# Two-layer graph kernel: gating of the near-block loads, placement of the layer-norm square roots on ScalarE, and evacuation of the last propagation chunk

A Trainium2 kernel in raw Bass, reviewed for correctness before it was run.

## The reference

~~~python
import numpy as np
import jax
import jax.numpy as jnp
def _softmax(x, axis=-1):
    return jax.nn.softmax(x, axis=axis)
def _gelu(x):
    return jax.nn.gelu(x, approximate=True)
def _silu(x):
    return jax.nn.silu(x)
def _sigmoid(x):
    return jax.nn.sigmoid(x)
def _layernorm(x, axis=-1, eps=1e-05):
    m = jnp.mean(x, axis=axis, keepdims=True)
    v = jnp.var(x, axis=axis, keepdims=True)
    return (x - m) / jnp.sqrt(v + eps)
def _scatter_add(tgt, idx, src, axis=0):
    return tgt.at[idx].add(src)
def _segment_sum(src, seg, n):
    return jax.ops.segment_sum(src, seg, n)
kernel_name = 'mk_adj_preln_d2_adj_r2_9c2e24'
def setup_inputs(seed: int=0):
    np.random.seed(seed)
    _w = jnp.asarray
    def _rec_inputs():
        import jax
        import jax.numpy as jnp
        _gk = jax.random.key(seed)
        x = -0.0005207 + 1.001 * jax.random.normal(jax.random.fold_in(_gk, 1), (4096, 128), jnp.float32)
        _w = (1.0 + jnp.arange(4096, dtype=jnp.float32)) ** (-0.5)
        _w = _w / _w.mean()
        _pij = jnp.clip(0.00390625 * _w[:, None] * _w[None, :], 0.0, 1.0)
        _a = jax.random.uniform(jax.random.fold_in(_gk, 2), (4096, 4096)) < _pij
        _a = jnp.logical_or(_a, jnp.eye(4096, dtype=bool))
        _af = _a.astype(jnp.float32)
        _af = _af * jax.random.uniform(jax.random.fold_in(_gk, 3), (4096, 4096), jnp.float32, 0.05, 1)
        adj = _af
        return (x, adj)
    x, adj = _rec_inputs()
    def _L0_gnn_setup():
        import jax, jax.numpy as jnp
        import numpy as np
        N = 4096
        D_IN = 128
        D_OUT = 128
        key = jax.random.key(seed)
        k1, k2, k3 = jax.random.split(key, 3)
        input = jax.random.normal(k1, (N, D_IN), dtype=jnp.float32)
        adjacencyMatrix = jax.random.uniform(k2, (N, N), dtype=jnp.float32)
        W = jax.random.normal(k3, (D_OUT, D_IN), dtype=jnp.float32) * (1.0 / np.sqrt(D_IN))
        return {'input': input, 'adjacencyMatrix': adjacencyMatrix, 'W': W}
    _L0_gnn_all = _L0_gnn_setup()
    _L0_gnn_in = {k: v for k, v in _L0_gnn_all.items() if k in ('W',)}
    del _L0_gnn_all
    def _L1_gnn_setup():
        import jax, jax.numpy as jnp
        import numpy as np
        N = 10000
        D = 128
        F = 128
        K = F // 8
        key = jax.random.key(seed)
        k1, k2, k3, k4, k5 = jax.random.split(key, 5)
        h = jax.random.normal(k1, (N, D), dtype=jnp.float32)
        adj = jax.random.uniform(k2, (N, N), dtype=jnp.float32)
        W1 = jax.random.normal(k3, (D, K), dtype=jnp.float32) * 0.05
        W2 = jax.random.normal(k4, (K, D, F), dtype=jnp.float32) * 0.05
        b = jax.random.normal(k5, (K, F), dtype=jnp.float32) * 0.05
        return {'h': h, 'adj': adj, 'W1': W1, 'W2': W2, 'b': b}
    _L1_gnn_all = _L1_gnn_setup()
    _L1_gnn_in = {k: v for k, v in _L1_gnn_all.items() if k in ('W1', 'W2', 'b')}
    del _L1_gnn_all
    return {'x': x, 'adj': adj, 'L0_gnn_W': _L0_gnn_in['W'], 'L1_gnn_W1': _L1_gnn_in['W1'], 'L1_gnn_W2': _L1_gnn_in['W2'], 'L1_gnn_b': _L1_gnn_in['b']}
def reference(x, adj, L0_gnn_W, L1_gnn_W1, L1_gnn_W2, L1_gnn_b):
    import jax
    import jax.numpy as jnp
    def _L0_gnn_ref(input, adjacencyMatrix, W):
        import jax, jax.numpy as jnp
        import numpy as np
        N = 4096
        D_IN = 128
        D_OUT = 128
        d_inv_sqrt = jnp.sum(adjacencyMatrix, axis=1) ** (-0.5)
        A_norm = adjacencyMatrix * d_inv_sqrt[:, None] * d_inv_sqrt[None, :]
        h = A_norm @ input
        return h @ W.T
    def _L1_gnn_ref(h, adj, W1, W2, b):
        import jax, jax.numpy as jnp
        import numpy as np
        N = 10000
        D = 128
        F = 128
        K = F // 8
        node = h @ W1
        hw = jnp.einsum('nc,kcf->nkf', h, W2)
        x = jnp.einsum('nk,nkf->nf', node, hw)
        x = adj @ x
        x = x + node @ b
        return jax.nn.relu(x)
    h = jnp.maximum(_layernorm(x, axis=-1), 0.0)
    x = x + _L0_gnn_ref(h, adj, L0_gnn_W)
    h = jnp.maximum(_layernorm(x, axis=-1), 0.0)
    x = x + _L1_gnn_ref(h, adj, L1_gnn_W1, L1_gnn_W2, L1_gnn_b)
    return x
_drawn_inputs = setup_inputs
def setup_inputs(seed=0):
    import zlib
    import numpy as np
    out = dict(_drawn_inputs(seed))
    spreads = {}
    factors = {}
    for name, (base, spread) in spreads.items():
        noise = np.random.default_rng([zlib.crc32(name.encode()), seed]).standard_normal(out[name].shape)
        drawn = base * np.exp(spread * noise) if base else spread * noise
        out[name] = jnp.asarray(drawn.astype(out[name].dtype))
    for name, factor in factors.items():
        out[name] = (out[name] * factor).astype(out[name].dtype)
    return out
~~~

## The kernel before

This version failed with a semaphore race:

~~~text
SemaphoreRace: SP (I-60) increments semaphore 106:near_landed0 from 16 to 32 and is not ordered after DVE (I-1405)'s wait for it >= 16, which can be met by SP (I-52) (incremented it to 16) and also by this update: on hardware the wait may pass after either.
~~~

~~~python
from contextlib import ExitStack
import concourse.bass as bass
from concourse import mybir
P = 128
ALU = mybir.AluOpType
ACT = mybir.ActivationFunctionType
F32 = mybir.dt.float32
F32R = mybir.dt.float32r
class Steps:
    def __init__(self, sem, base=0):
        self.sem, self.base, self.n = sem, base, 0
    def inc(self, instruction):
        instruction.then_inc(self.sem, 1)
        self.n += 1
    def wait(self, eng):
        eng.wait_ge(self.sem, self.base + self.n)
def two_graph_layers(nc, x_in, adj, adj_t, w_t, w1, w2, b, out):
    N, F = x_in.shape
    K = w1.shape[1]
    T = N // P
    CH = 512
    NC = N // CH
    G = CH // P
    R = 8
    RS = 4
    W = 6
    KQ = CH // F
    Q = K // KQ
    UJ = 4
    NU = T // UJ
    EPS = 1e-5
    X_LOTS = [(0, 4), (4, 16), (16, T)]
    assert F == P and NC == 8 and NU == 8 and T % R == 0
    with ExitStack() as ctx:
        def sb(name, shape, dtype=F32):
            return ctx.enter_context(nc.sbuf_tensor(name, shape, dtype))
        def sem(name):
            return ctx.enter_context(nc.semaphore(name))
        def alloc(stack, name, shape, dtype=F32):
            return stack.enter_context(nc.sbuf_tensor(name, shape, dtype))
        xs = sb("xs", [P, N])
        tail_sum = sb("tail_sum", [P, CH])
        near = sb("near", [P, 2, P])
        part_blk = sb("part_blk", [P, 2, P])
        feat = sb("feat", [P, 2, F])
        w_ts = sb("w_ts", [P, F])
        w1_raw = sb("w1_raw", [P, K])
        bs = sb("bs", [K, F])
        ident = sb("ident", [P, P])
        ones = sb("ones", [P, 2])
        eps = sb("eps", [P, 1])
        zero = sb("zero", [P, 1])
        stats = sb("stats", [P, T, 6])
        tmp = sb("tmp", [P, 5, T])
        ln = sb("ln", [P, T, 2])
        natsum = sb("natsum", [P, T])
        rows = sb("rows", [P, T])
        root = sb("root", [P, T])
        dnew = sb("dnew", [P, 2])
        deg = sb("deg", [P, T])
        coef = sb("coef", [P, 2, 2])
        ln2 = sb("ln2", [P, G, 2])
        node = sb("node", [P, 2, G * K])
        act2 = sb("act2", [P, 2, CH])
        w1_hi = sb("w1_hi", [P, P], F32R)
        w1_lo = sb("w1_lo", [P, P], F32R)
        far_w = (T - W) * P
        with ExitStack() as early:
            far = alloc(early, "far", [P, 2, far_w])
            ring = alloc(early, "ring", [P, R, N])
            part = alloc(early, "part", [P, N])
        with ExitStack() as early:
            w2_hi = alloc(early, "w2_hi", [P, K * F], F32R)
            w2_lo = alloc(early, "w2_lo", [P, K * F], F32R)
            prods = alloc(early, "prods", [P, G, 2 * KQ * F])
            prop_g = alloc(early, "prop_g", [P, CH])
            h2 = alloc(early, "h2", [P, CH])
            h2_hi = alloc(early, "h2_hi", [P, 2, CH], F32R)
            h2_lo = alloc(early, "h2_lo", [P, 2, CH], F32R)
        w2_raw = prods[:, 0:2, :].rearrange("p t n -> p (t n)")
        adj_hi = sb("adj_hi", [P, 2, UJ * CH], F32R)
        adj_lo = sb("adj_lo", [P, 2, UJ * CH], F32R)
        stage_2 = 2 * K * F + 6 * CH + 2 * G * KQ * F
        sb("rest_of_stage_2_buffers", [P, stage_2 - 4 * UJ * CH])
        prop_t = sb("prop_t", [P, N])
        node_t = prop_t[0:K, :]
        units = sb("units", [P, NU * UJ * CH])
        unit = [units[:, s * UJ * CH:(s + 1) * UJ * CH] for s in range(NU)]
        accs = sb("accs", [P, G, KQ * F])
        mixed_hi = sb("mixed_hi", [P, N], F32R)
        mixed_lo = sb("mixed_lo", [P, N], F32R)
        assert 3 * K * F <= 2 * far_w
        ps = [ctx.enter_context(nc.psum_tensor(f"ps{i}", [P, CH], F32)) for i in range(8)]
        tail, psrow = ps[7], ps[7][:, 0:1]
        total = [ps[NC - 2 - c] for c in range(NC - 1)]
        ps_y, ps_node = ps[6], ps[6]
        ps_t, ps_node_t = ps[7], ps[7]
        def mix_bank(q, t):
            return ps[q + 2 * (t % 2)] if q >= 2 else ps[q]
        def scalar_banks(t):
            return [0] if t == 0 else [0, 1]
        s_x = [sem(f"x_landed{i}") for i in range(len(X_LOTS))]
        s_w = sem("weights_landed")
        s_far = [sem(f"far_landed{i}") for i in range(2)]
        s_near = [sem(f"near_landed{i}") for i in range(2)]
        s_ring = [sem(f"strip_landed{i}") for i in range(RS)]
        s_unit = [sem(f"unit_landed{i}") for i in range(NU)]
        s_const = sem("constants_set")
        s_natsum = sem("natural_part_summed")
        s_part = sem("part_block_ready")
        s_strip_read = sem("strip_read_by_vector")
        s_tail = sem("tail_product_ready")
        s_tail_added = sem("tail_added")
        s_rowps = sem("rowsum_in_psum")
        s_rows = sem("rowsum_ready")
        s_root = sem("root_ready")
        s_coef = sem("coefficients_ready")
        s_feat = sem("features_ready")
        s_step = sem("step_multiplied")
        s_done = sem("chunk_complete")
        s_v = sem("vector_steps")
        s_var = sem("variance_ready")
        s_std = sem("std_ready")
        s_evac = sem("propagated_out_of_psum_by_scalar")
        s_evacv = sem("propagated_out_of_psum_by_vector")
        s_pg = sem("propagated_group_copied")
        s_y = sem("y_ready")
        s_x1 = sem("x1_ready")
        s_passed = sem("scalar_wait_passed")
        s_var2 = sem("variance2_ready")
        s_std2 = sem("std2_ready")
        s_ln2 = sem("ln2_ready")
        s_h2 = sem("h2_ready")
        s_tr = sem("h2_transposed")
        s_h2t = sem("h2t_copied")
        s_nodeps = sem("node_in_psum")
        s_node = sem("node_copied")
        s_node_t = sem("node_t_copied")
        s_prod = sem("mix_products_ready")
        s_bank = [sem(f"mix_bank_read{q}") for q in range(Q)]
        s_pool = sem("pool_steps")
        s_sum = sem("tile_sums_read")
        s_mixed = sem("mixed_ready")
        s_w_split = sem("weights_hi_ready")
        s_w_lo = sem("weights_lo_ready")
        s_h2t_lo = sem("h2t_lo_ready")
        s_hi = sem("unit_hi_ready")
        s_lo = sem("unit_lo_ready")
        s_pass = sem("pool_wait_passed")
        s_um = sem("unit_multiplied")
        s_relu = sem("chunk_activated")
        s_back = sem("chunk_transposed_back")
        s_res = sem("chunk_result_ready")
        s_out = sem("result_stored")
        block = ctx.enter_context(nc.Block())
        adj_u = adj_t.rearrange("(u j p) i -> u p j i", j=UJ, p=P)
        def tile(buf, t):
            return buf[:, t * P:(t + 1) * P]
        def near_of(k):
            return min(W, T - k)
        def near_loads(k):
            first = min(near_of(k), R - k % R)
            return [(k, first)] + ([(k + first, near_of(k) - first)] if first < near_of(k) else [])
        def strip_loads(k):
            left = [(0, k - W + 1)] if k >= W else []
            return left + ([(k + 1, T)] if k + 1 < T else [])
        def landed(loads, k, every):
            return 16 * sum(len(loads(i)) for i in range(k % every, k + 1, every))
        def at(buf, start, size):
            return buf[:, bass.ds(start, size)]
        @block.sync
        def _(sp):
            def load_rows(k):
                if k + W - 1 >= R:
                    sp.wait_ge(s_step, k + W - R)
                    sp.wait_ge(s_strip_read, k + W - R)
                for first, n in near_loads(k):
                    sp.dma_start(ring[:, first % R:first % R + n, k * P:(k + 1) * P],
                                 adj_t[first * P:(first + n) * P, k * P:(k + 1) * P].rearrange(
                                     "(d p) i -> p d i", p=P)).then_inc(s_near[k % 2], 16)
                if k + W < T:
                    if k >= 2:
                        sp.wait_ge(s_natsum, k - 1)
                    sp.dma_start(far[:, k % 2, 0:N - (k + W) * P],
                                 adj[k * P:(k + 1) * P, (k + W) * P:N]).then_inc(s_far[k % 2], 16)
            def load_x(lot):
                a, b = X_LOTS[lot]
                sp.dma_start(xs[:, a * F:b * F].rearrange("p (t f) -> p t f", f=F),
                             x_in[a * P:b * P, :].rearrange("(t p) f -> p t f", p=P)).then_inc(s_x[lot], 16)
            load_rows(0)
            load_x(0)
            for k in range(T):
                for a, b in strip_loads(k):
                    sp.dma_start(ring[:, k % R, a * P:b * P],
                                 adj_t[k * P:(k + 1) * P, a * P:b * P]).then_inc(s_ring[k % RS], 16)
                if k + 1 < T:
                    load_rows(k + 1)
                if k + 1 < len(X_LOTS):
                    load_x(k + 1)
            def load_unit(c, u):
                sp.dma_start(unit[u].rearrange("p (j i) -> p j i", j=UJ),
                             adj_u[u][:, :, bass.ds(c * CH, CH)]).then_inc(s_unit[u], 16)
            sp.wait_ge(s_step, T)
            sp.wait_ge(s_strip_read, T)
            for u in range(NU):
                load_unit(0, u)
            with sp.Fori(1, NC) as c:
                for u in range(NU):
                    sp.wait_ge(s_lo, c * NU + (u + 1 - NU))
                    load_unit(c, u)
            sp.wait_ge(s_out, 16 * NC)
        @block.gpsimd
        def _(pool):
            nc.gpsimd.memset(eps[:, :], EPS).then_inc(s_const, 1)
            nc.gpsimd.memset(zero[:, :], 0.0).then_inc(s_const, 1)
            nc.gpsimd.memset(w1_hi[:, K:P].bitcast(F32), 0.0).then_inc(s_const, 1)
            nc.gpsimd.memset(w1_lo[:, K:P].bitcast(F32), 0.0).then_inc(s_const, 1)
            nc.gpsimd.memset(ones[:, :], 1.0).then_inc(s_const, 1)
            nc.gpsimd.memset(ident[:, :], 0.0).then_inc(s_const, 1)
            pool.wait_ge(s_const, 6)
            nc.gpsimd.affine_select(out=ident[:, :], in_=ident[:, :], compare_op=ALU.not_equal, fill=1.0, base=0,
                                    pattern=[[-1, P]], channel_multiplier=1).then_inc(s_const, 1)
            def merge(g, t, step):
                idx = g * G + t
                p, a = prods[:, t, :], accs[:, t, :]
                pool.wait_ge(s_bank[Q - 1], idx + 1)
                if len(scalar_banks(t)) > 1:
                    pool.wait_ge(s_bank[1], idx + 1)
                    step.inc(nc.gpsimd.tensor_tensor(a, a, p[:, CH:2 * CH], ALU.add))
                    step.wait(pool)
                step.inc(nc.gpsimd.tensor_tensor(a[:, 0:2 * F], a[:, 0:2 * F], a[:, 2 * F:4 * F], ALU.add))
                step.wait(pool)
                step.inc(nc.gpsimd.tensor_tensor(a[:, 0:F], a[:, 0:F], a[:, F:2 * F], ALU.add))
                pool.wait_ge(step.sem, step.base + step.n)
                pool.sem_inc(s_pass, 1)
                dst = bass.ds(g * CH + t * P, P)
                step.inc(nc.gpsimd.tensor_copy(mixed_hi[:, dst], a[:, 0:F]))
                pool.wait_ge(step.sem, step.base + step.n)
                pool.sem_inc(s_pass, 1)
                nc.gpsimd.tensor_tensor(mixed_lo[:, dst], a[:, 0:F], mixed_hi[:, dst].bitcast(F32),
                                        ALU.subtract).then_inc(s_mixed, 1)
            with pool.Fori(0, NC) as g:
                per = sum(2 + len(scalar_banks(t)) for t in range(G))
                step = Steps(s_pool, g * per)
                for t in range(G):
                    merge(g, t, step)
                assert step.n == per
        @block.scalar
        def _(act):
            act.dma_start(w_ts[:, :], w_t).then_inc(s_w, 16)
            act.dma_start(w1_raw[:, :], w1).then_inc(s_w, 16)
            act.dma_start(bs[:, :], b).then_inc(s_w, 16)
            act.wait_ge(s_const, 7)
            def sum_rows(k):
                n = N - (k + W) * P
                act.wait_ge(s_far[k % 2], 16 * (k // 2 + 1))
                nc.scalar.activation(far[:, k % 2, 0:n], far[:, k % 2, 0:n], ACT.Copy,
                                     accum_out=natsum[:, k:k + 1]).then_inc(s_natsum, 1)
            def std_x(lot):
                n = X_LOTS[lot][1] - X_LOTS[lot][0]
                act.wait_ge(s_var, lot + 1)
                nc.scalar.activation(tmp[:, 0, 0:n], tmp[:, 4, 0:n], ACT.Sqrt, bias=zero[:, 0:1]).then_inc(s_std, 1)
            std_x(0)
            sum_rows(0)
            for k in range(T):
                act.wait_ge(s_rows, k + 1)
                nc.scalar.activation(root[:, k:k + 1], rows[:, k:k + 1], ACT.Sqrt,
                                     bias=zero[:, 0:1]).then_inc(s_root, 1)
                act.wait_ge(s_coef, k + 1)
                if k >= 2:
                    act.wait_ge(s_step, k - 1)
                nc.scalar.activation(feat[:, k % 2, :], tile(xs, k), ACT.Relu, scale=coef[:, k % 2, 0:1],
                                     bias=coef[:, k % 2, 1:2]).then_inc(s_feat, 1)
                if k + 1 < len(X_LOTS):
                    std_x(k + 1)
                if k + 1 + W < T:
                    sum_rows(k + 1)
                if k == T - W:
                    act.wait_ge(s_natsum, T - W)
                    act.dma_start(w2_raw.rearrange("c (k f) -> c k f", f=F),
                                  w2.rearrange("k c f -> c k f")).then_inc(s_w, 16)
                if k == T - W + 2:
                    act.wait_ge(s_w, 64)
                    nc.scalar.activation(w2_hi[:, :], w2_raw, ACT.Copy).then_inc(s_w_split, 1)
                    nc.scalar.activation(w1_hi[:, 0:K], w1_raw[:, :], ACT.Copy).then_inc(s_w_split, 1)
            act.wait_ge(s_done, 1)
            nc.scalar.activation(prop_g[:, :], total[0][:, :], ACT.Copy).then_inc(s_pg, 1)
            def leave_psum(c):
                act.wait_ge(s_done, c + 1)
                nc.scalar.activation(prop_t[:, c * CH:(c + 1) * CH], total[c][:, :], ACT.Copy).then_inc(s_evac, 1)
            def pass_wait(semaphore, value):
                act.wait_ge(semaphore, value)
                act.sem_inc(s_passed, 1)
            def copy_group(g):
                pass_wait(s_y, g)
                nc.scalar.activation(prop_g[:, :], at(prop_t, g * CH, CH), ACT.Copy).then_inc(s_pg, 1)
            def std(g):
                act.wait_ge(s_var2, g + 1)
                nc.scalar.activation(tmp[:, 0, 0:G], tmp[:, 4, 0:G], ACT.Sqrt, bias=zero[:, 0:1]).then_inc(s_std2, 1)
            def normed(g, first=False):
                if not first:
                    act.wait_ge(s_tr, g)
                pass_wait(s_ln2, g + 1)
                for t in range(G):
                    nc.scalar.activation(tile(h2, t), at(xs, g * CH + t * P, P), ACT.Relu, scale=ln2[:, t, 0:1],
                                         bias=ln2[:, t, 1:2]).then_inc(s_h2, 1)
            def high_part(g, par, slot_used=True):
                act.wait_ge(s_tr, g + 1)
                if slot_used:
                    act.wait_ge(s_prod, (g - 1) * (Q * G))
                nc.scalar.activation(h2_hi[:, par, :], ps_t[:, :], ACT.Copy).then_inc(s_h2t, 1)
            def copy_node_t(g):
                pass_wait(s_nodeps, g + 1)
                nc.scalar.activation(node_t[:, bass.ds(g * CH, CH)], ps_node_t[0:K, :], ACT.Copy).then_inc(s_node_t, 1)
            def products(g, par, t, first=False):
                idx = g * G + t
                if not first:
                    act.wait_ge(s_mixed, idx - G + 1)
                act.wait_ge(s_node, g + 1)
                for q in scalar_banks(t):
                    act.wait_ge(s_prod, g * (Q * G) + (t * Q + q + 1))
                    for kk in range(KQ):
                        k = q * KQ + kk
                        ins = nc.scalar.activation(prods[:, t, k * F:(k + 1) * F], mix_bank(q, t)[:, kk * F:(kk + 1) * F],
                                                   ACT.Copy, scale=node[:, par, t * K + k:t * K + k + 1])
                    ins.then_inc(s_bank[q], 1)
            def group(g, par, first=False, more=2, slot_used=True):
                if more > 1:
                    copy_group(g + 2)
                products(g, par, 0, first)
                if more > 0:
                    normed(g + 1)
                products(g, par, 1, first)
                if more > 0:
                    high_part(g + 1, 1 - par, slot_used)
                products(g, par, 2, first)
                if more > 1:
                    std(g + 2)
                products(g, par, 3, first)
                if more > 0:
                    copy_node_t(g + 1)
            leave_psum(2)
            leave_psum(4)
            std(0)
            normed(0, first=True)
            act.wait_ge(s_evacv, 1)
            copy_group(1)
            leave_psum(6)
            high_part(0, 0, slot_used=False)
            std(1)
            copy_node_t(0)
            act.wait_ge(s_evac, 3)
            act.wait_ge(s_evacv, 4)
            group(0, 0, first=True, slot_used=False)
            group(1, 1)
            with act.Fori(1, NC // 2 - 1) as it:
                group(it * 2, 0)
                group(it * 2 + 1, 1)
            group(NC - 2, 0, more=1)
            group(NC - 1, 1, more=0)
            act.wait_ge(s_prod, Q * T)
            def activate(c, h):
                act.wait_ge(s_um, c * NU + NU)
                nc.scalar.activation(act2[:, h, :], ps[h][:, :], ACT.Relu).then_inc(s_relu, 1)
            def store(c):
                act.wait_ge(s_res, c + 1)
                act.dma_start(out.rearrange("(t p) f -> p t f", p=P)[:, bass.ds(c * G, G), :],
                              at(xs, c * CH, CH).rearrange("p (t f) -> p t f", f=F)).then_inc(s_out, 16)
            def chunk(c, h, first=False):
                for u in range(NU):
                    if not (first and u < 2):
                        act.wait_ge(s_um, c * NU + (u - 1))
                    act.wait_ge(s_unit[u], c * 16 + 16)
                    nc.scalar.activation(adj_hi[:, u % 2, :], unit[u], ACT.Copy).then_inc(s_hi, 1)
                    if u == 1 and not first:
                        activate(c - 1, 1 - h)
                    if u == 5 and not first:
                        store(c - 1)
            chunk(0, 0, first=True)
            chunk(1, 1)
            with act.Fori(1, NC // 2) as it:
                chunk(it * 2, 0)
                chunk(it * 2 + 1, 1)
            activate(NC - 1, 1)
            store(NC - 1)
        @block.vector
        def _(dve):
            v = Steps(s_v)
            def then(instruction, step):
                step.inc(instruction)
                step.wait(dve)
            def variance(st, n, step):
                total, gap, sq, var = tmp[:, 1, 0:n], tmp[:, 2, 0:n], tmp[:, 3, 0:n], tmp[:, 4, 0:n]
                step.inc(nc.vector.tensor_tensor(total, st[:, 0:n, 1], st[:, 0:n, 4], ALU.add))
                step.inc(nc.vector.tensor_tensor(gap, st[:, 0:n, 1], st[:, 0:n, 4], ALU.subtract))
                then(nc.vector.tensor_tensor(sq, st[:, 0:n, 2], st[:, 0:n, 5], ALU.add), step)
                then(nc.vector.tensor_scalar(sq, sq, 1.0 / F, EPS, ALU.mult, ALU.add), step)
                then(nc.vector.tensor_tensor(gap, gap, gap, ALU.mult), step)
                return nc.vector.scalar_tensor_tensor(out=var, in0=gap, scalar=0.25, in1=sq, op0=ALU.mult, op1=ALU.add)
            def inverse_root(square, rt, dst, s, step):
                then(nc.vector.reciprocal(dst, rt), step)
                then(nc.vector.tensor_tensor(s, dst, dst, ALU.mult), step)
                then(nc.vector.tensor_tensor(s, s, square, ALU.mult), step)
                then(nc.vector.tensor_scalar(s, s, -0.5, 1.5, ALU.mult, ALU.add), step)
                then(nc.vector.tensor_tensor(dst, dst, s, ALU.mult), step)
            def ln_scales(n, dst, step):
                rstd = tmp[:, 0, 0:n]
                inverse_root(tmp[:, 4, 0:n], tmp[:, 0, 0:n], tmp[:, 2, 0:n], tmp[:, 3, 0:n], step)
                rstd = tmp[:, 2, 0:n]
                step.inc(nc.vector.tensor_copy(dst[:, 0:n, 0], rstd))
                return nc.vector.scalar_tensor_tensor(out=dst[:, 0:n, 1], in0=tmp[:, 1, 0:n], scalar=-0.5, in1=rstd,
                                                      op0=ALU.mult, op1=ALU.mult)
            def norm_x(lot):
                a, b = X_LOTS[lot]
                dve.wait_ge(s_x[lot], 16)
                for t in range(a, b):
                    v.inc(nc.vector.bn_stats(stats[:, t, :], tile(xs, t)))
                v.wait(dve)
                variance(stats[:, a:b, :], b - a, v).then_inc(s_var, 1)
                dve.wait_ge(s_std, lot + 1)
                then(ln_scales(b - a, ln[:, a:b, :], v), v)
            def near_sum(k):
                def block(d):
                    return ring[:, (k + d) % R, k * P:(k + 1) * P]
                dve.wait_ge(s_near[k % 2], landed(near_loads, k, 2))
                terms = [block(d) for d in range(near_of(k))]
                if k >= 1:
                    terms.append(ring[:, (k - 1) % R, k * P:(k + 1) * P])
                if k >= 2:
                    terms.append(tile(part, k))
                if k >= 2:
                    dve.wait_ge(s_rowps, k - 1)
                two, rest = [near[:, 0, :], near[:, 1, :]], terms[4:]
                last = part_blk[:, k % 2, :]
                if len(terms) == 3:
                    then(nc.vector.tensor_tensor(two[0], terms[0], terms[1], ALU.add), v)
                    return nc.vector.tensor_tensor(last, two[0], terms[2], ALU.add)
                for i in range(2):
                    v.inc(nc.vector.tensor_tensor(two[i], terms[2 * i], terms[2 * i + 1], ALU.add))
                for n, term in enumerate(rest):
                    dve.wait_ge(v.sem, v.n - 1)
                    v.inc(nc.vector.tensor_tensor(two[n % 2], two[n % 2], term, ALU.add))
                v.wait(dve)
                return nc.vector.tensor_tensor(last, two[0], two[1], ALU.add)
            def degree(k):
                dve.wait_ge(s_rowps, k + 1)
                if k + W < T:
                    dve.wait_ge(s_natsum, k + 1)
                    nc.vector.tensor_tensor(rows[:, k:k + 1], psrow, natsum[:, k:k + 1], ALU.add).then_inc(s_rows, 1)
                else:
                    nc.vector.tensor_copy(rows[:, k:k + 1], psrow).then_inc(s_rows, 1)
                dve.wait_ge(s_root, k + 1)
                inverse_root(rows[:, k:k + 1], root[:, k:k + 1], deg[:, k:k + 1], dnew[:, 0:1], v)
                if k >= 2:
                    dve.wait_ge(s_feat, k - 1)
                nc.vector.tensor_scalar(coef[:, k % 2, :], ln[:, k, :], deg[:, k:k + 1], None,
                                        ALU.mult).then_inc(s_coef, 1)
            near_sum(0).then_inc(s_part, 1)
            norm_x(0)
            degree(0)
            for k in range(T):
                strip = ring[:, k % R, :]
                dve.wait_ge(s_ring[k % RS], landed(strip_loads, k, RS))
                if k + 1 < T:
                    near_sum(k + 1).then_inc(s_part, 1)
                if k + 2 < T:
                    rest = slice((k + 2) * P, N)
                    if k == 0:
                        v.inc(nc.vector.tensor_copy(part[:, rest], strip[:, rest]))
                    else:
                        v.inc(nc.vector.tensor_tensor(part[:, rest], part[:, rest], strip[:, rest], ALU.add))
                dve.wait_ge(s_tail, k + 1)
                if k == 0:
                    nc.vector.tensor_copy(tail_sum[:, :], tail[:, :]).then_inc(s_tail_added, 1)
                else:
                    dve.wait_ge(s_tail_added, k)
                    nc.vector.tensor_tensor(tail_sum[:, :], tail_sum[:, :], tail[:, :], ALU.add)\
                        .then_inc(s_tail_added, 1)
                v.wait(dve)
                dve.wait_ge(s_part, min(k + 2, T))
                dve.sem_inc(s_strip_read, 1)
                if k + 1 < T:
                    degree(k + 1)
                if k + 1 < len(X_LOTS):
                    norm_x(k + 1)
                if k == T - 2:
                    dve.wait_ge(s_w_split, 2)
                    nc.vector.tensor_tensor(w2_lo[:, :], w2_raw, w2_hi[:, :].bitcast(F32),
                                            ALU.subtract).then_inc(s_w_lo, 1)
                    nc.vector.tensor_tensor(w1_lo[:, 0:K], w1_raw[:, :], w1_hi[:, 0:K].bitcast(F32),
                                            ALU.subtract).then_inc(s_w_lo, 1)
            def leave_psum(c):
                dve.wait_ge(s_done, c + 1)
                nc.vector.tensor_copy(prop_t[:, c * CH:(c + 1) * CH], total[c][:, :]).then_inc(s_evacv, 1)
            dve.wait_ge(s_w_lo, 2)
            leave_psum(1)
            def prep_x1(g, step):
                dve.wait_ge(s_y, g + 1)
                for t in range(G):
                    xt = at(xs, g * CH + t * P, P)
                    step.inc(nc.vector.scalar_tensor_tensor(out=xt, in0=tile(ps_y, t), scalar=at(deg, g * G + t, 1),
                                                            in1=xt, op0=ALU.mult, op1=ALU.add))
                step.wait(dve)
                dve.sem_inc(s_x1, 1)
            def prep_var(g, step):
                for t in range(G):
                    step.inc(nc.vector.bn_stats(stats[:, t, :], at(xs, g * CH + t * P, P)))
                step.wait(dve)
                variance(stats, G, step).then_inc(s_var2, 1)
            def prep_ln(g, step):
                dve.wait_ge(s_std2, g + 1)
                then(ln_scales(G, ln2, step), step)
                dve.sem_inc(s_ln2, 1)
            def prep_lo(g, par):
                dve.wait_ge(s_h2t, g + 1)
                nc.vector.tensor_tensor(h2_lo[:, par, :], ps_t[:, :], h2_hi[:, par, :].bitcast(F32),
                                        ALU.subtract).then_inc(s_h2t_lo, 1)
            def copy_node(g, par):
                dve.wait_ge(s_nodeps, g + 1)
                nc.vector.tensor_copy(node[:, par, :], ps_node[:, 0:G * K]).then_inc(s_node, 1)
            def combine(g, par, t, step, first=False):
                idx = g * G + t
                if not first:
                    dve.wait_ge(s_mixed, idx - G + 1)
                dve.wait_ge(s_node, g + 1)
                dve.wait_ge(s_bank[0], idx + 1)
                mine = [q for q in range(Q) if q not in scalar_banks(t)]
                for q in mine:
                    dve.wait_ge(s_prod, g * (Q * G) + (t * Q + q + 1))
                    for kk in range(KQ):
                        k = q * KQ + kk
                        acc = accs[:, t, kk * F:(kk + 1) * F]
                        before = acc
                        if q == mine[0]:
                            before = prods[:, t, kk * F:(kk + 1) * F]
                        elif kk < KQ - 1:
                            dve.wait_ge(step.sem, step.base + (step.n - KQ + 2))
                        else:
                            dve.wait_ge(s_bank[q - 1], idx + 1)
                        ins = nc.vector.scalar_tensor_tensor(out=acc, in0=mix_bank(q, t)[:, kk * F:(kk + 1) * F],
                                                             scalar=node[:, par, t * K + k:t * K + k + 1],
                                                             in1=before, op0=ALU.mult, op1=ALU.add)
                        if kk < KQ - 1:
                            step.inc(ins)
                        else:
                            ins.then_inc(s_bank[q], 1)
            def group(g, par, step, first=False, more=2):
                combine(g, par, 0, step, first)
                combine(g, par, 1, step, first)
                if more > 1:
                    prep_x1(g + 2, step)
                if more > 0:
                    prep_lo(g + 1, 1 - par)
                if more > 1:
                    prep_var(g + 2, step)
                combine(g, par, 2, step, first)
                if more > 0:
                    copy_node(g + 1, 1 - par)
                if more > 1:
                    prep_ln(g + 2, step)
                combine(g, par, 3, step, first)
            prep_x1(0, v)
            prep_var(0, v)
            leave_psum(3)
            leave_psum(5)
            dve.wait_ge(s_tail_added, T)
            nc.vector.tensor_copy(prop_t[:, N - CH:N], tail_sum[:, :]).then_inc(s_evacv, 1)
            prep_ln(0, v)
            prep_x1(1, v)
            prep_var(1, v)
            prep_lo(0, 0)
            prep_ln(1, v)
            copy_node(0, 0)
            group(0, 0, v, first=True)
            per = 2 * ((KQ - 1) * sum(Q - len(scalar_banks(t)) for t in range(G)) + PREP)
            group(1, 1, v)
            base = v.n - per
            with dve.Fori(1, NC // 2 - 1) as it:
                step = Steps(s_v, it * per + base)
                group(it * 2, 0, step)
                group(it * 2 + 1, 1, step)
                assert step.n == per, (step.n, per)
            step = Steps(s_v, base + per * (NC // 2 - 1))
            group(NC - 2, 0, step, more=1)
            group(NC - 1, 1, step, more=0)
            dve.wait_ge(s_mixed, T)
            dve.wait_ge(s_prod, Q * T)
            def add_back(c, h):
                dve.wait_ge(s_back, c + 1)
                nc.vector.tensor_tensor(at(xs, c * CH, CH), ps[2 + h][:, :], at(xs, c * CH, CH),
                                        ALU.add).then_inc(s_res, 1)
            def chunk(c, h, first=False):
                for u in range(NU):
                    dve.wait_ge(s_hi, c * NU + (u + 1))
                    nc.vector.tensor_tensor(adj_lo[:, u % 2, :], unit[u], adj_hi[:, u % 2, :].bitcast(F32),
                                            ALU.subtract).then_inc(s_lo, 1)
                    if u == 3 and not first:
                        add_back(c - 1, 1 - h)
            chunk(0, 0, first=True)
            chunk(1, 1)
            with dve.Fori(1, NC // 2) as it:
                chunk(it * 2, 0)
                chunk(it * 2 + 1, 1)
            add_back(NC - 1, 1)
        @block.tensor
        def _(pe):
            pe.wait_ge(s_const, 7)
            def row_sum(k, slot):
                pe.wait_ge(s_part, k + 1)
                nc.tensor.matmul(psrow, part_blk[:, slot, :], ones[:, 0:1], start=True, stop=True)\
                    .then_inc(s_rowps, 1)
            def y_product(g, first=False, node_used=True):
                if not first:
                    pe.wait_ge(s_x1, g)
                    if node_used:
                        pe.wait_ge(s_node, g - 1)
                pe.wait_ge(s_pg, g + 1)
                for t in range(G):
                    ins = nc.tensor.matmul(tile(ps_y, t), tile(prop_g, t), w_ts[:, :], start=True, stop=True)
                ins.then_inc(s_y, 1)
            def step1(k, j, slot, first=False, last=False):
                f = feat[:, j % 2, :]
                pe.wait_ge(s_feat, k + 1)
                nc.tensor.matmul(tail[:, :], f, slot(NC - 1), start=True, stop=True).then_inc(s_tail, 1)
                for c in range(NC - 1):
                    if c == 3 and not last:
                        pe.wait_ge(s_tail_added, k + 1)
                        row_sum(k + 1, (j + 1) % 2)
                    ins = nc.tensor.matmul(total[c][:, :], f, slot(c), start=first, stop=last)
                    if last:
                        if c < NC - 2:
                            ins.then_inc(s_done, 1)
                        if c == 3:
                            y_product(0, first=True)
                ins.then_inc(s_step, 1)
            def strip_of(k):
                return lambda c: ring[:, k % R, c * CH:(c + 1) * CH]
            ring_flat = ring[:, :, :].rearrange("p r n -> p (r n)")
            row_sum(0, 0)
            for k in range(RS):
                pe.wait_ge(s_ring[k], landed(strip_loads, k, RS))
                step1(k, k, strip_of(k), first=(k == 0))
            with pe.Fori(1, T // RS - 1) as it:
                half = pe.snap((it & 1) * (RS * N))
                for j in range(RS):
                    pe.wait_ge(s_ring[j], it * 32 + (landed(strip_loads, RS + j, RS) - 32))
                    step1(it * RS + j, j, lambda c: ring_flat[:, bass.ds(half + (j * N + c * CH), CH)])
            for k in range(T - RS, T):
                pe.wait_ge(s_ring[k % RS], landed(strip_loads, k, RS))
                step1(k, k % RS, strip_of(k), last=(k == T - 1))
            pe.wait_ge(s_w_lo, 2)
            def transposes(g, first=False):
                if not first:
                    pe.wait_ge(s_node_t, g)
                pe.wait_ge(s_h2, (g + 1) * G)
                for t in range(G):
                    ins = nc.tensor.transpose(tile(ps_t, t), tile(h2, t), ident[:, :])
                ins.then_inc(s_tr, 1)
            def three(dst, left, right, first=True, last=True):
                (lh, ll), (rh, rl) = left, right
                nc.tensor.matmul(dst, lh, rh, start=first, stop=False)
                nc.tensor.matmul(dst, lh, rl, start=False, stop=False)
                return nc.tensor.matmul(dst, ll, rh, start=False, stop=last)
            def nodes(g, par, more=True):
                if more:
                    pe.wait_ge(s_x1, g + 2)
                pe.wait_ge(s_h2t_lo, g + 1)
                h = (h2_hi[:, par, :], h2_lo[:, par, :])
                for t in range(G):
                    three(ps_node[:, t * K:(t + 1) * K], [tile(x, t) for x in h], (w1_hi[:, 0:K], w1_lo[:, 0:K]))
                three(ps_node_t[:, :], (w1_hi[:, :], w1_lo[:, :]), h).then_inc(s_nodeps, 1)
            def mix_products(g, par, t, first=False):
                for q in range(Q):
                    if first and t == 0 and q == 0:
                        pe.wait_ge(s_evac, 3)
                        pe.wait_ge(s_evacv, 4)
                    back = 1 if q < 2 else 2
                    if not (first and t < back):
                        pe.wait_ge(s_bank[q], g * G + (t + 1 - back))
                    cols = slice(q * CH, (q + 1) * CH)
                    three(mix_bank(q, t)[:, :], (tile(h2_hi[:, par, :], t), tile(h2_lo[:, par, :], t)),
                          (w2_hi[:, cols], w2_lo[:, cols])).then_inc(s_prod, 1)
            def group(g, par, first=False, more=2):
                mix_products(g, par, 0, first)
                if more > 1:
                    y_product(g + 2)
                mix_products(g, par, 1, first)
                if more > 0:
                    transposes(g + 1)
                mix_products(g, par, 2)
                if more > 0:
                    nodes(g + 1, 1 - par, more > 1)
                mix_products(g, par, 3)
            y_product(1, node_used=False)
            transposes(0, first=True)
            nodes(0, 0)
            group(0, 0, first=True)
            group(1, 1)
            with pe.Fori(1, NC // 2 - 1) as it:
                group(it * 2, 0)
                group(it * 2 + 1, 1)
            group(NC - 2, 0, more=1)
            group(NC - 1, 1, more=0)
            pe.wait_ge(s_mixed, T)
            pe.wait_ge(s_node_t, NC)
            def back(c, h, bank_used=True):
                if bank_used:
                    pe.wait_ge(s_res, c - 1)
                pe.wait_ge(s_relu, c + 1)
                for t in range(G):
                    ins = nc.tensor.transpose(tile(ps[2 + h], t), tile(act2[:, h, :], t), ident[:, :])
                ins.then_inc(s_back, 1)
            def chunk(c, h, first=False, bank_used=True):
                nc.tensor.matmul(ps[h][:, :], bs[:, :], node_t[:, bass.ds(c * CH, CH)], start=True, stop=False)
                for u in range(NU):
                    mixed = [(tile(mixed_hi, u * UJ + j), tile(mixed_lo, u * UJ + j)) for j in range(UJ)]
                    pe.wait_ge(s_hi, c * NU + (u + 1))
                    for j in range(UJ):
                        for m in mixed[j]:
                            nc.tensor.matmul(ps[h][:, :], m, adj_hi[:, u % 2, j * CH:(j + 1) * CH],
                                             start=False, stop=False)
                    pe.wait_ge(s_lo, c * NU + (u + 1))
                    for j in range(UJ):
                        ins = nc.tensor.matmul(ps[h][:, :], mixed[j][0], adj_lo[:, u % 2, j * CH:(j + 1) * CH],
                                               start=False, stop=(u == NU - 1 and j == UJ - 1))
                    ins.then_inc(s_um, 1)
                    if u == 2 and not first:
                        back(c - 1, 1 - h, bank_used)
            chunk(0, 0, first=True)
            chunk(1, 1, bank_used=False)
            chunk(2, 0, bank_used=False)
            chunk(3, 1)
            with pe.Fori(2, NC // 2) as it:
                chunk(it * 2, 0)
                chunk(it * 2 + 1, 1)
            back(NC - 1, 1)
PREP = 4 + 4 + 5 + 5 + 2
def kernel(x, adj, L0_gnn_W, L1_gnn_W1, L1_gnn_W2, L1_gnn_b):
    import numpy as np
    import concourse.bacc as bacc
    from concourse.bass_utils import run_bass_kernel_spmd
    adj = np.asarray(adj)
    arrays = {
        "x": np.ascontiguousarray(x),
        "adj": np.ascontiguousarray(adj),
        "adj_t": np.ascontiguousarray(adj.T),
        "w_t": np.ascontiguousarray(np.asarray(L0_gnn_W).T),
        "w1": np.ascontiguousarray(L1_gnn_W1),
        "w2": np.ascontiguousarray(L1_gnn_W2),
        "b": np.ascontiguousarray(L1_gnn_b),
    }
    nc = bacc.Bacc("TRN2", target_bir_lowering=False, num_devices=1)
    args = [nc.dram_tensor(n, a.shape, mybir.dt.from_np(a.dtype), kind="ExternalInput").ap() for n, a in arrays.items()]
    out = nc.dram_tensor("out", arrays["x"].shape, F32, kind="ExternalOutput").ap()
    two_graph_layers(nc, *args, out)
    result = run_bass_kernel_spmd(nc, [arrays], core_ids=[0])
    return result.results[0]["out"]
~~~

## The change

The first pass streams adjacency strips through an eight-slot ring. It forms each row's degree from near blocks, a running partial sum and a naturally laid out far part, so propagation can begin before a whole pass has finished. The change makes SP wait until the near sum two rows back is complete before it reuses that row's landing semaphore. It also places each later square root at the point in ScalarE's stream where its variance can be available. Chunk 6 now leaves PSUM on the step semaphore, because `s_done` covers only chunks 0 to 5.

~~~diff
--- before.py
+++ after.py
@@ -170,8 +170,10 @@
             return buf[:, bass.ds(start, size)]
         @block.sync
         def _(sp):
             def load_rows(k):
+                if k >= 2:
+                    sp.wait_ge(s_part, k - 1)
                 if k + W - 1 >= R:
                     sp.wait_ge(s_step, k + W - R)
                     sp.wait_ge(s_strip_read, k + W - R)
                 for first, n in near_loads(k):
@@ -270,10 +272,10 @@
                 if k >= 2:
                     act.wait_ge(s_step, k - 1)
                 nc.scalar.activation(feat[:, k % 2, :], tile(xs, k), ACT.Relu, scale=coef[:, k % 2, 0:1],
                                      bias=coef[:, k % 2, 1:2]).then_inc(s_feat, 1)
-                if k + 1 < len(X_LOTS):
-                    std_x(k + 1)
+                if 1 <= k < len(X_LOTS):
+                    std_x(k)
                 if k + 1 + W < T:
                     sum_rows(k + 1)
                 if k == T - W:
                     act.wait_ge(s_natsum, T - W)
@@ -285,9 +287,12 @@
                     nc.scalar.activation(w1_hi[:, 0:K], w1_raw[:, :], ACT.Copy).then_inc(s_w_split, 1)
             act.wait_ge(s_done, 1)
             nc.scalar.activation(prop_g[:, :], total[0][:, :], ACT.Copy).then_inc(s_pg, 1)
             def leave_psum(c):
-                act.wait_ge(s_done, c + 1)
+                if c < NC - 2:
+                    act.wait_ge(s_done, c + 1)
+                else:
+                    act.wait_ge(s_step, T)
                 nc.scalar.activation(prop_t[:, c * CH:(c + 1) * CH], total[c][:, :], ACT.Copy).then_inc(s_evac, 1)
             def pass_wait(semaphore, value):
                 act.wait_ge(semaphore, value)
                 act.sem_inc(s_passed, 1)
~~~

## The check

The check is the build for the chip, then a run in the instruction-level simulator with its race detector on. The run must end, and the outputs must be finite and agree with the reference within bounds. The ways it can end:

A. it passes
B. a data race: two accesses to the same memory (SBUF, PSUM or DRAM) that nothing orders, a PSUM bank conflict among them
C. a semaphore race: a wait that different increments can meet, or an increment or clear that is not ordered with a wait and can change what the wait sees
D. deadlock or hang: instructions wait on each other for ever, whether the build finds the cycle, the simulator stops, or the run times out
E. NaN or inf turns up in an output or on the way
F. wrong values: finite, but they differ from the reference by more than the check allows
G. a read of memory that was never written or still holds another tile's data, or an access out of bounds
H. the build refuses the kernel: no space, an operand or instruction that the hardware rules do not allow, or a check of the builder such as low-precision accumulation
I. the chip stops the program with an error

## The review, before the run

**Near semaphores.** `load_rows(k)` now starts with `sp.wait_ge(s_part, k - 1)`. `near_sum(k-2)` makes the (k-1)th increment of `s_part`, and it has already passed its wait on `s_near[k % 2]`. The reported race is therefore ordered. A row that wraps the ring issues two DMAs, as at k=3 (5+1 blocks). `landed` waits for both (16 to 48 on `s_near[1]`), and nothing waits on 32.

**Does the new wait close a cycle?** `near_sum(k-2)` runs in DVE iteration k-3. It needs strip k-3 and near k-2, both issued earlier by SP. No cycle.

**Ring reuse.** Near load k touches slots up to (k+5)%8, whose last strip was k-3. `s_step` and `s_strip_read >= k-2` cover it from k=3 on. Strip k+4 reuses `s_ring[k%4]` after both counters reach k+2, so the waits for strip k have passed. PE's loop formula gives 32 for k=4, 64 for k=8, 48 for k=6 and 80 for k=10, which matches one load below k=6 and two from there on.

**Coverage.** Strip k gets columns k-5..k from near loads and the rest from `strip_loads`. A degree is near 0..5, plus strip k-1, plus `part` (strips 0..k-2), plus the far tail. No block is missed or doubled.

**Square roots.** `std_x(1)` now follows `feat(1)`. DVE reaches `norm_x(1)` after `degree(1)`, which needs natsum 2 from ACT iteration 0. `std_x(2)` follows `feat(2)`, and `norm_x(2)` follows `degree(2)`, whose natsum 3 comes after `std_x(1)`. `load_x(2)` is issued in SP iteration 1 after waits that are already satisfiable. No cycle.

**Bank 7.** The order is tail product, DVE add, `row_sum`, DVE `degree`, next tail. It is held by `s_tail_added`, `s_rowps` and the rows/root/coef/feat chain.

**Evacuation.** `s_done` gets six increments (c < 6). Chunk 6 waits on `s_step` 32, attached to its own last matmul (4+24+4 steps). Mix products wait for `s_evac` 3 and `s_evacv` 4, and six banks plus the tail supply exactly those counts.

**Aliased SBUF, in floats.** `far` is 0–6656, `ring` 6656–39424, `part` 39424–43520.
- The w2 buffers end at 6144, inside `far`, and are loaded after natsum 26.
- `prop_g`, `h2` and `prop_t` lie in slots 0–2, whose last strips are 24–26, finished before `s_done`.
- `units` occupy 15360–31744 and wait for `s_step` and `s_strip_read` at T.
- `adj_hi` and `adj_lo` replace w2 and `prods` after `s_prod` 128 and `s_mixed` 32.

**Second stage.** `ps[6]` alternates y and node under `s_x1` and `s_node`. `ps[7]` alternates transposes and node_t under `s_h2t_lo` and `s_node_t`. Group 6 has no y product, but `s_h2t_lo` 8 follows DVE's copy of node 6. The DVE step count is 27+20 per group, so 94 per loop trip, which agrees with `per`. Pool's 3+4+4+4 also agrees.

**PSUM bits.** The Trainium skill's PSUM page says a first matmul clears the written bits of its whole bank. Node groups share bank 6, but each runs its three matmuls before the next begins. Open propagation groups sit in banks 0–6, away from `row_sum`.

**Third stage.** Unit reload waits on `s_lo`. The two adj buffers and `act2` are freed by `s_um`, banks 0/1 by `s_relu`, and banks 2/3 by `s_res`. The final `back`, `add_back` and `store` balance at 8.

**Uninitialised reads and numerics.** Columns K to P of `w1_hi` and `w1_lo` are zeroed. Reads of `part` start at tile 2, as do its writes. Degrees are positive because of the diagonal. Square roots get a Newton step, and rounded products carry a low part.

**Least trusted.** `s_bank[1]` is incremented by DVE at t=0 and by ACT otherwise. DVE's own wait on it may pass after ACT's next increment. PE waits for the earlier count before making the next product, so the increments themselves are ordered. A very strict detector is the remaining risk. The second and third stages were also not shown to have run in the previous attempt.

Chances: A 73%, B 6%, C 8%, D 5%, E 1%, F 4%, G 1%, H 1%, I 1%.

Forecast: A

## The result

The version passed the check.

## Why

The run shown decides the outcome. The build, the simulator and the race detector accepted every ordering in this version, and the values agreed. What follows is the reasoning from the code.

**The reported race.** Rows 0 and 2 both land on `s_near[0]`, with one DMA each, so the count goes 16, then 32. In the old code `load_rows(2)` had no guard, because `if k + W - 1 >= R` is 7 >= 8 there. Row 2's load could therefore raise the count before `near_sum(0)` had passed its wait for 16. Now `sp.wait_ge(s_part, k - 1)` asks for 1 at k=2, and the first increment of `s_part` is attached to the last add of `near_sum(0)`, behind that wait.

From k=3 on the new line adds no order. `s_strip_read` >= k-2 is raised only after `dve.wait_ge(s_part, min(k + 2, T))`, which already implies `s_part` >= k-1.

- Starting the guard at k >= 3 would bring the race back.
- Asking for k+1 would hang. SP's wait stands before the near DMA of row k, and the increment it wants stands after `near_sum(k)`'s wait for that same DMA.

**Square roots.** In the old ScalarE order `std_x(1)` stood before `sum_rows(1)`. On DVE `degree(1)` stands before `norm_x(1)`. `std_x(1)` waits for `s_var` 2 from `norm_x(1)`, while `degree(1)` waits for `s_natsum` 2 from `sum_rows(1)`, so neither could move. This is worked out from the code. The earlier run shows only the race, so the hang itself was not run.

Now `std_x(1)` follows root 1, which is all of ScalarE's work that `degree(1)` still needed, and `feat(1)`, which itself waits for `degree(1)`. `std_x(2)` has the same position one row later. Placing it in the same iteration but before the root's Sqrt would hang, because `degree(k)` waits for `s_root`.

**Last chunk.** `if c < NC - 2: ins.then_inc(s_done, 1)` gives six increments, for c = 0 to 5. The old `leave_psum(6)` waited for seven and could never have passed (not run). `s_step` is attached to the c=6 matmul of every step, 4+24+4 = 32 in all, so `act.wait_ge(s_step, T)` means that bank's last product has landed.

**Early y product.** `y_product(0, first=True)` writes `ps[6]`, which is `total[0]`, while chunks 4 to 6 are still to be multiplied. `pe.wait_ge(s_pg, g + 1)` holds it until ScalarE has copied `total[0]`. The remaining chunks are in banks 2, 1 and 0.

**Shared bank counter.** DVE makes the t=0 increment of `s_bank[1]` and ScalarE the later ones. PE waits for the earlier count before the next product, and ScalarE waits for that product, so the increments come in a fixed order. The detector did not report it.

**Not settled.** The run does not show which of the three edits were each necessary, by what rule the detector accepted `s_bank[1]`, or how much margin the values have.

## On a chip

The Trainium skill's page on VectorE warns that high-rate semaphore increments from one engine can deadlock another on trn2, and asks kernels with dense completion increments from several engines to space them; this kernel attaches an increment to nearly every VectorE and GpSimd instruction and to many on ScalarE and TensorE, and nothing shown says whether the simulator models that. How closely the simulator's Sqrt and float32r rounding follow the silicon is also not shown.

## The review in hindsight

The forecast was right. Three steps decided it: matching `s_part` k-1 with `near_sum(k-2)`, following `degree(1)` and `degree(2)` against the new places of `std_x`, and counting six `s_done` increments against 32 on `s_step`.

Two gaps are real but harmless. The review justified the new near wait for all rows and did not notice that only k=2 needs it, since `s_strip_read` already implies it later. It also checked the new orders without saying what the old ones did. By the code, the old `std_x(1)` and `leave_psum(6)` each held a wait that could not be met, which the reported race did not show; the second and third edits mend them.

The place it trusted least, `s_bank[1]`, drew no report. Its argument that PE keeps the increments themselves in order is consistent with that.

## What to carry to other kernels

When loads alternate between two landing semaphores, check the first reuse separately: a guard tied to ring capacity may start one row too late, as it did here at row 2. After a tool reports one fault, count the rest of the kernel before running again, because a first report can hide waits that nothing will ever meet. When a wait is moved within one engine's stream, write down what the other engine must finish first, and make sure none of it stands behind the moved wait.
